# A change to a kernel

A Trainium2 kernel in Tile. Each change is traced through the code before it is run; then its result is given, and at the end why.

## The inputs

From the reference program:

~~~python
kernel_name = 'mk_sandwich_d1_jaxref_r4_2f2326'
~~~

The reference program's inputs, by name, type and shape:

~~~text
L0_attn_x: float32 [16, 512, 256]
L0_attn_Wk: float32 [256, 256]
L0_attn_Wv: float32 [256, 256]
L0_attn_Wr: float32 [256, 256]
L0_attn_Wo: float32 [256, 256]
L0_attn_spatial_decay: float32 [256]
L0_attn_spatial_first: float32 [256]
L0_attn_mix_k: float32 [256]
L0_attn_mix_v: float32 [256]
L0_attn_mix_r: float32 [256]
L0_ffn_gate_w: float32 [8, 256]
L0_ffn_gate_b: float32 [8]
L0_ffn_w1: float32 [8, 256, 256]
L0_ffn_b1: float32 [8, 256]
L0_ffn_w3: float32 [8, 256, 256]
L0_ffn_b3: float32 [8, 256]
L0_ffn_w2: float32 [8, 256, 256]
L0_ffn_b2: float32 [8, 256]
L0_ffn_ws1: float32 [512, 256]
L0_ffn_bs1: float32 [512]
L0_ffn_ws3: float32 [512, 256]
L0_ffn_bs3: float32 [512]
L0_ffn_ws2: float32 [256, 512]
L0_ffn_bs2: float32 [256]
~~~

## The kernel

This version passes the check below.

~~~python
from contextlib import ExitStack
import concourse.bass as bass
import concourse.tile as tile
from concourse import mybir
from concourse.masks import make_identity
from concourse._compat import with_exitstack
F32 = mybir.dt.float32
U32 = mybir.dt.uint32
AF = mybir.ActivationFunctionType
ALU = mybir.AluOpType
AX = mybir.AxisListType
P = 128
EPS = 1e-5
BS = 256
R_TO, R_GATE, R_END, RW = 256, 257, 258, 272
ORDERED = {
    mybir.EngineType.PE,
    mybir.EngineType.DVE,
    mybir.EngineType.Activation,
    mybir.EngineType.SP,
}
PERIOD = 10.0
START = [0.0, 10.0, 20.0, 30.0]
ROW = {'x': -7.7, 'sum': -4.7, 'sq': -3.2, 'xn': -0.7, 'pt': -0.69, 'mix': 0.8, 'r': 3.3, 'k0': 2.61, 'k1': 2.82, 'd0': 3.81, 'f0': 7.3, 'd1': 7.31, 'f1': 8.6, 'po0': 9.7, 'po1': 12.7, 'x2': 12.91, 'stc': 12.92, 'xr': 17.3, 'pu': 18.91, 'pg': 19.52, 'pc': 20.53, 'sel': 21.5, 'pl': 18.92}
ROWS = {1: {'x': -8.3, 'sum': -5.6, 'sq': -2.51, 'xn': -2.5, 'pt': -1.99, 'mix': 0.0, 'r': 5.5, 'd0': 5.51, 'f1': 9.8, 'po0': 11.4, 'po1': 12.4, 'x2': 14.11, 'stc': 14.21, 'xr': 18.1, 'pu': 20.21, 'pg': 20.33, 'pc': 20.34, 'sel': 20.35, 'pl': 20.22}, 3: {'xn': -0.1, 'pt': 0.01, 'f0': 7.0, 'd1': 7.01, 'f1': 8.3, 'po0': 11.39, 'po1': 11.4, 'x2': 11.41, 'stc': 11.42, 'xr': 16.0, 'pu': 17.61, 'sel': 21.2, 'pl': 17.92}, 0: {'x': -7.3, 'sq': -1.0, 'xn': -0.99, 'pt': -0.98, 'mix': -0.97, 'r': 6.6, 'k0': -0.29, 'k1': -0.08, 'd0': 6.61, 'f0': 6.62, 'd1': 6.63, 'f1': 7.8, 'po0': 12.59, 'po1': 12.6, 'x2': 12.71, 'stc': 12.72, 'xr': 17.6, 'pu': 19.31, 'pg': 20.32, 'pc': 21.83, 'sel': 21.84, 'pl': 19.32}, 2: {'sq': -3.51, 'xn': -3.5, 'd0': 3.71, 'f0': 5.9, 'd1': 5.91, 'f1': 7.2, 'po0': 10.6, 'po1': 11.6, 'x2': 11.61, 'stc': 12.52, 'xr': 16.6, 'pu': 16.91, 'pc': 20.23, 'sel': 21.2, 'pl': 16.92}}
CONST_AT = -4
WHOLE_AT = -4.1
X_PARTS = 2
VSTATS = 1
LEAD = 1
TURN_FIRST = True
PHASE = 0.2
BESIDE = [9, 4, 5]
EARLY = 8
LAST_BESIDE = 6
XR_COPY = 'pool'
FILL = [0.262, 0.689, 1.047, 1.217, 1.746, 4.634]
Z_AFTER = [2, 3]
K_FIRST = 1.0
K_LAST = 32.0
FINE = 0
FETCH = 4.8
FETCH_Y = 3.2
BIAS = 2.0
BLANKS_AT = 0.5
BLANKS_GAP = 1.0
GATHER = -0.1
GATHER_Z = 0.1
CONCLUDE = 1.4
PUT = 3.0
C_MK, C_MV, C_MR, C_W, C_U, C_S1, C_S3, C_END = 0, 2, 4, 6, 8, 10, 14, 18
@with_exitstack
def kernel_body(
    ctx: ExitStack,
    tc: tile.TileContext,
    x: bass.AP,
    wa: bass.AP,
    cols: bass.AP,
    gw: bass.AP,
    gb: bass.AP,
    we: bass.AP,
    bs2: bass.AP,
    ws1: bass.AP,
    ws3: bass.AP,
    ws2: bass.AP,
    out: bass.AP,
):
    nc = tc.nc
    B, T, C = x.shape
    E, _, WE = we.shape
    FS = ws1.shape[2]
    NT, NC, NS = T // P, C // P, FS // P
    F = 256
    GW = P // NT
    NF = F // P
    O_W1, O_W3, O_W2 = 0, NC * F, 2 * NC * F
    O_B2 = O_W2 + NF * C
    O_B1 = O_B2 + C
    O_B3 = O_B1 + NF
    assert O_B3 + NF == WE
    H = C // 4
    N = B * T
    full = [max(0, -((E * (BS - 1) - 2 * T * (b + 1)) // BS)) for b in range(B)]
    LEFT = (2 * N - E) // P + E - 2 * full[B - 2]
    SINGLE = E - 1
    PAIRS = -((SINGLE - LEFT) // 2)
    PSUM = bass.MemoryType.PSUM
    DRAM = bass.MemoryType.DRAM
    ENG = mybir.EngineType
    ctx.enter_context(tc.manual_schedule(engines=ORDERED))
    const = ctx.enter_context(tc.tile_pool(name="const", bufs=1))
    xp = ctx.enter_context(tc.tile_pool(name="xp", bufs=2))
    wk = ctx.enter_context(tc.tile_pool(name="wk", bufs=1))
    sm = ctx.enter_context(tc.tile_pool(name="sm", bufs=2))
    wp = ctx.enter_context(tc.tile_pool(name="wp", bufs=3 + LEAD))
    dram = ctx.enter_context(tc.tile_pool(name="dram", bufs=1, space=DRAM))
    ps = ctx.enter_context(tc.tile_pool(name="ps", bufs=8, space=PSUM))
    def bank(shape, name):
        return ps.tile(shape, F32, tag="bank", name=name)
    def rows(a):
        return a.rearrange("(t p) c -> p t c", p=P)
    def load_x(b, parts=1):
        t = xp.tile([P, NT, C], F32, tag="x", name=f"x{b}", bufs=3)
        n = NT // parts
        for i in range(parts):
            nc.sync.dma_start(out=t[:, i * n : (i + 1) * n], in_=rows(x[b])[:, i * n : (i + 1) * n])
        return t
    LAST = PAIRS + SINGLE
    STRETCH = N + BS
    NR = E * STRETCH + BS
    xbuf = dram.tile([NR, RW], F32, tag="xbuf", name="xbuf")
    ybuf = dram.tile([2 * N, C], F32, tag="ybuf", name="ybuf")
    AFTER = mybir.DependencyInfo(mybir.DependencyClass.Sync, mybir.DependencyReason.DATA)
    stored = {"x": [], "y": []}
    BEHIND = mybir.DependencyInfo(mybir.DependencyClass.NoSync, mybir.DependencyReason.DATA)
    tail = {"last": None, "stores": []}
    def pool(ins):
        for n in tail["stores"] or ([tail["last"]] if tail["last"] else []):
            tc.add_manual_dep(ins.ins, n, BEHIND, reason="order")
        tail.update(last=ins.ins.name, stores=[])
        return ins
    def store(what, ins, pooled=True):
        if pooled:
            if tail["last"]:
                tc.add_manual_dep(ins.ins, tail["last"], BEHIND, reason="order")
            tail["stores"].append(ins.ins.name)
        tc.declare_no_dep(ins.ins, group=f"{what}_stores", reason="rows of their own")
        tc.declare_no_dep(ins.ins, group=f"{what}_loads", reason="rows of their own")
        tc.add_to_no_dep_group(f"{what}_stores", ins.ins)
        stored[what].append(ins.ins.name)
    def load(what, ins, names):
        tc.add_to_no_dep_group(f"{what}_loads", ins.ins)
        for n in names:
            tc.add_manual_dep(ins.ins, n, AFTER, reason="the rows that it reads")
    xt = {0: load_x(0, X_PARTS)}
    colt = const.tile([P, C_END], F32, tag="cols", name="colt")
    nc.scalar.dma_start(out=colt, in_=cols)
    wat = []
    for i in range(4):
        t = const.tile([P, NC, C], F32, tag=f"wa{i}", name=f"wa{i}")
        nc.scalar.dma_start(out=t, in_=wa[i])
        wat.append(t)
    wkT, wvT, wrT, woT = wat
    xt[1] = load_x(1)
    ident = const.tile([P, P], F32, tag="ident", name="ident")
    make_identity(nc, ident)
    ones = const.tile([P, P], F32, tag="ones", name="ones")
    nc.vector.memset(ones, 1.0)
    before = const.tile([P, P], F32, tag="before", name="before")
    nc.gpsimd.affine_select(
        before, ones, pattern=[[1, P]], compare_op=ALU.is_gt, fill=0.0, base=0, channel_multiplier=-1
    )
    half = const.tile([P, NT], F32, tag="half", name="half")
    nc.vector.memset(half, -0.5)
    gwt = const.tile([P, NC, GW], F32, tag="gw", name="gwt")
    nc.vector.memset(gwt, 0.0)
    nc.gpsimd.dma_start(out=gwt[:, :, 0:E], in_=gw)
    gbt = const.tile([P, E], F32, tag="gb", name="gbt")
    nc.gpsimd.dma_start(out=gbt, in_=gb.to_broadcast([P, E]))
    bs2t = const.tile([P, C], F32, tag="bs2", name="bs2t")
    nc.gpsimd.dma_start(out=bs2t, in_=bs2.to_broadcast([P, C]))
    ws1t = const.tile([P, NC, FS], F32, tag="ws1", name="ws1t")
    ws3t = const.tile([P, NC, FS], F32, tag="ws3", name="ws3t")
    ws2t = const.tile([P, NS, C], F32, tag="ws2", name="ws2t")
    for t, src in ((ws1t, ws1), (ws3t, ws3), (ws2t, ws2)):
        nc.sync.dma_start(out=t, in_=src)
    consts = {}
    def the_constants():
        def counted(shape, pattern, name, by_partition=0):
            u = wk.tile(shape, U32, tag="silu", name=f"{name}_u", bufs=3)
            nc.gpsimd.iota(u, pattern=pattern, base=0, channel_multiplier=by_partition)
            f = const.tile(shape, F32, tag=name, name=name)
            nc.vector.tensor_copy(f, u)
            consts[name] = f
        counted([P, NT, 2, E], [[0, 2 * NT], [1, E]], "iota")
        counted([P, max(PAIRS, SINGLE), E], [[1, max(PAIRS, SINGLE)], [0, E]], "slot")
        counted([P, E], [[STRETCH, E]], "carry")
        counted([P, E], [[STRETCH, E]], "first")
        rest = const.tile([P, E], F32, tag="rest", name="rest")
        nc.vector.memset(rest, 0.0)
        counted([P, NT], [[2 * P, NT]], "token", 2)
        blank = const.tile([P, RW], F32, tag="blank", name="blank")
        nc.vector.memset(blank, 0.0)
        nc.vector.tensor_scalar(
            blank[:, R_TO : R_TO + 1].bitcast(U32), consts["token"][:, 0:1], float(2 * N), None, ALU.add
        )
        consts.update(rest=rest, blank=blank)
    ew = const.tile([P, NC], F32, tag="ew", name="ew")
    nc.scalar.activation(ew, colt[:, C_W : C_W + NC], AF.Exp, scale=1.0 / T)
    eu = const.tile([P, NC], F32, tag="eu", name="eu")
    nc.scalar.activation(eu, colt[:, C_U : C_U + NC], AF.Exp, scale=1.0 / T)
    def whole_weights():
        for w, c in ((wkT, C_MK), (wvT, C_MV), (wrT, C_MR)):
            m = colt[:, c + 1 : c + 2]
            f = sm.tile([P, 1], F32, tag="fac", name=f"fac{c}")
            nc.vector.tensor_scalar(f, m, -1.0, 1.0, ALU.mult, ALU.add)
            nc.vector.tensor_add(f, f, m)
            nc.vector.tensor_scalar(w[:, 1, :], w[:, 1, :], f, None, ALU.mult)
    x2s = dram.tile([B, P, NT * C], F32, tag="x2s", name="x2s")
    zs = dram.tile([B, P, NT * C], F32, tag="zs", name="zs")
    def stats(srcs, st, mv, t0=0):
        for i, s in enumerate(srcs):
            nc.vector.bn_stats(st[:, t0 + i, :], s)
            nc.vector.bn_aggr(mv[:, t0 + i, :], st[:, t0 + i, :])
    def moments(what, n=NT):
        k = f"{what[0]}{n}"
        return (
            sm.tile([P, n, 6], F32, tag=f"st_{k}", name=f"st_{what}"),
            sm.tile([P, n, 2], F32, tag=f"mv_{k}", name=f"mv_{what}"),
        )
    def scales(mean, var, what, n=NT, m=-1.0, v=1.0):
        k = f"{what[0]}{n}"
        rs = sm.tile([P, n], F32, tag=f"rs_{k}", name=f"rs_{what}")
        nb = sm.tile([P, n], F32, tag=f"nb_{k}", name=f"nb_{what}")
        pool(nc.gpsimd.tensor_scalar(rs, var, v, EPS, ALU.mult, ALU.add))
        pool(nc.gpsimd.tensor_tensor(rs, rs, half[:, 0:n], ALU.pow))
        if m != 1.0:
            pool(nc.gpsimd.tensor_scalar(nb, mean, m, None, ALU.mult))
            mean = nb
        pool(nc.gpsimd.tensor_tensor(nb, mean, rs, ALU.mult))
        return rs, nb
    def normalise(dst, src, s, t):
        rs, nb = s
        nc.scalar.activation(dst, src, AF.Identity, bias=nb[:, t : t + 1], scale=rs[:, t : t + 1])
    def transposed(src, c, name):
        p = bank([P, T], name)
        for t in range(NT):
            nc.tensor.transpose(p[:, t * P : (t + 1) * P], src[:, t, c * P : (c + 1) * P], ident)
        return p
    gs = {}
    def front(b):
        it = {}
        def sums():
            if b < VSTATS:
                it["st"], it["mv"] = moments(f"a{b}")
                stats([xt[b][:, t, :] for t in range(NT)], it["st"], it["mv"])
                it["xn"] = wk.tile([P, NT, C], F32, tag="xn", name=f"xn{b}")
                return
            xn = it["xn"] = wk.tile([P, NT, C], F32, tag="xn", name=f"xn{b}")
            sums = it["sums"] = sm.tile([P, 2, NT], F32, tag="sums", name=f"sums{b}")
            for t in range(NT):
                nc.scalar.activation(xn[:, t, :], xt[b][:, t, :], AF.Identity, accum_out=sums[:, 0, t : t + 1])
            mean = it["mean"] = sm.tile([P, NT], F32, tag="mean", name=f"mean{b}")
            pool(nc.gpsimd.tensor_scalar(mean, sums[:, 0, :], -1.0 / C, None, ALU.mult))
        def squares():
            if b < VSTATS:
                mv = it["mv"]
                it["s"] = scales(mv[:, :, 0], mv[:, :, 1], f"a{b}")
                return
            xn, sums, mean = it["xn"], it["sums"], it["mean"]
            for t in range(NT):
                nc.scalar.activation(
                    xn[:, t, :], xt[b][:, t, :], AF.Square, bias=mean[:, t : t + 1], accum_out=sums[:, 1, t : t + 1]
                )
            it["s"] = scales(mean, sums[:, 1, :], f"a{b}", m=1.0, v=1.0 / C)
        def norm():
            for t in range(NT):
                normalise(it["xn"][:, t, :], xt[b][:, t, :], it["s"], t)
        def turn():
            xn = it.pop("xn")
            p0 = it["p0"] = transposed(xn, 0, f"pt0_{b}")
            p1 = transposed(xn, 1, f"pt1_{b}")
            xx = it["xx"] = wk.tile([P, T], F32, tag="xx", name=f"xx{b}")
            pool(nc.gpsimd.memset(xx[:H, 0:1], 0.0))
            pool(nc.gpsimd.memset(xx[H:P, T - 1 : T], 0.0))
            nc.scalar.copy(xx[:H, 1:T], p0[:H, 0 : T - 1])
            nc.scalar.copy(xx[H:P, 0 : T - 1], p0[H:P, 1:T])
            x1 = it["x1"] = wk.tile([P, T], F32, tag="x1", name=f"x1_{b}")
            nc.scalar.copy(x1, p1)
        def mix():
            d = wk.tile([P, T], F32, tag="d", name=f"d{b}")
            nc.vector.tensor_tensor(d, it["p0"], it["xx"], ALU.subtract)
            it["m"] = {}
            for n, c in (("k", C_MK), ("v", C_MV), ("r", C_MR)):
                m = wk.tile([P, T], F32, tag=f"m{n}", name=f"m{n}{b}")
                nc.vector.scalar_tensor_tensor(m, d, colt[:, c : c + 1], it["xx"], ALU.mult, ALU.add)
                it["m"][n] = m
        def project(w, n, o):
            p = bank([P, T], f"p{n}{b}_{o}")
            for c, r in enumerate((it["m"][n], it["x1"])):
                nc.tensor.matmul(p, w[:, c, o * P : (o + 1) * P], r, start=(c == 0), stop=(c == NC - 1))
            return p
        def receptance():
            er = it["er"] = wk.tile([P, NC, T], F32, tag="er", name=f"er{b}")
            for o in range(NC):
                nc.scalar.activation(er[:, o, :], project(wrT, "r", o), AF.Exp, scale=-1.0)
        w = [None, None]
        def kv(o):
            def work(n):
                return wk.tile([P, T], F32, tag=f"{n}{o}", name=f"{n}{b}_{o}")
            if o == 0:
                gs[b] = wk.tile([P, NC, T], F32, tag="g", name=f"g{b}")
            ek, ekv, sa, sb = work("ek"), work("ekv"), work("sa"), work("sb")
            pk = project(wkT, "k", o)
            nc.scalar.activation(ek, pk, AF.Exp)
            pv = project(wvT, "v", o)
            nc.vector.tensor_mul(ekv, ek, pv)
            decay = ew[:, o : o + 1].to_broadcast([P, T - 1])
            for s, src in ((sb, ek), (sa, ekv)):
                pool(nc.gpsimd.memset(s[:, 0:1], 0.0))
                nc.vector.tensor_tensor_scan(s[:, 1:T], decay, src[:, 0 : T - 1], 0.0, ALU.mult, ALU.add)
            w[o] = ek, ekv, sa, sb
        def divide(o):
            ek, ekv, sa, sb = w[o]
            nc.vector.scalar_tensor_tensor(sb, ek, eu[:, o : o + 1], sb, ALU.mult, ALU.add)
            nc.vector.scalar_tensor_tensor(sb, it["er"][:, o, :], 1.0, sb, ALU.add, ALU.mult)
            nc.vector.reciprocal(sb, sb)
        def finish(o):
            ek, ekv, sa, sb = w[o]
            nc.vector.scalar_tensor_tensor(sa, ekv, eu[:, o : o + 1], sa, ALU.mult, ALU.add)
            nc.vector.tensor_mul(gs[b][:, o, :], sa, sb)
        return dict(
            sum=sums, sq=squares, xn=norm, pt=turn, mix=mix, r=receptance, k0=lambda: kv(0), k1=lambda: kv(1),
            d0=lambda: divide(0), f0=lambda: finish(0), d1=lambda: divide(1), f1=lambda: finish(1),
        )
    xTs = {}
    x2t = {}
    selected = {}
    def back(b):
        g = gs.pop(b)
        st, mv = moments(f"b{b}")
        py = []
        def wo(j):
            p = bank([P, 2, C], f"po{b}_{j}")
            for i in range(2):
                t = 2 * j + i
                for c in range(NC):
                    nc.tensor.matmul(
                        p[:, i, :], g[:, c, t * P : (t + 1) * P], woT[:, c, :], start=(c == 0), stop=(c == NC - 1)
                    )
                py.append(p[:, i, :])
            stats(py[2 * j :], st, mv, 2 * j)
        wo(0)
        yield
        wo(1)
        s = scales(mv[:, :, 0], mv[:, :, 1], f"b{b}")
        yield
        x2 = x2t[b] = xp.tile([P, NT, C], F32, tag="x2", name=f"x2_{b}")
        for j in range(0, NT, 2):
            for t in (j, j + 1):
                normalise(x2[:, t, :], py[t], s, t)
            pool(nc.gpsimd.tensor_tensor(x2[:, j : j + 2], x2[:, j : j + 2], xt[b][:, j : j + 2], ALU.add))
        del xt[b]
        yield
        st, mv = moments(f"c{b}")
        stats([x2[:, t, :] for t in range(NT)], st, mv)
        s = scales(mv[:, :, 0], mv[:, :, 1], f"c{b}")
        yield
        if b < B - 2:
            nc.sync.dma_start(out=x2s[b], in_=x2t.pop(b).rearrange("p t c -> p (t c)"))
        xr = []
        for k in range(2):
            r = wk.tile([P, NT, RW], F32, tag=f"xr{k}", name=f"xr{k}_{b}")
            pool(nc.gpsimd.memset(r[:, :, R_END:], 0.0))
            if k == 0:
                for t in range(NT):
                    normalise(r[:, t, 0:C], x2[:, t, :], s, t)
            pool(
                nc.gpsimd.tensor_scalar(
                    r[:, :, R_TO].bitcast(U32), consts["token"], float(2 * T * b + k), None, ALU.add
                )
            )
            xr.append(r)
        yield
        xT = wk.tile([P, NC, T], F32, tag="xT", name=f"xT{b}", bufs=8)
        nc.scalar.copy(xT[:, 0, :], transposed(xr[0], 0, f"pu0_{b}"))
        nc.scalar.copy(xT[:, 1, :], transposed(xr[0], 1, f"pu1_{b}"))
        if XR_COPY == "dve":
            nc.vector.tensor_copy(xr[1][:, :, 0:C], xr[0][:, :, 0:C])
        elif XR_COPY == "pool":
            pool(nc.gpsimd.tensor_copy(xr[1][:, :, 0:C], xr[0][:, :, 0:C]))
        else:
            for t in range(NT):
                normalise(xr[1][:, t, 0:C], x2[:, t, :], s, t)
        xTs[b] = xT
        yield
        pl = bank([P, P], f"pl{b}")
        for c in range(NC):
            for t in range(NT):
                nc.tensor.matmul(
                    pl[t * GW : (t + 1) * GW, :],
                    gwt[:, c, :],
                    xT[:, c, t * P : (t + 1) * P],
                    start=(c == 0),
                    stop=(c == NC - 1),
                )
        lg = wk.tile([P, P], F32, tag="lg", name=f"lg{b}")
        nc.scalar.copy(lg, pl)
        yield
        pg = bank([P, NT, GW], f"pg{b}")
        nc.tensor.transpose(pg.rearrange("p t e -> p (t e)"), lg, ident)
        def small(n, k=E, dt=F32):
            return sm.tile([P, NT, k], dt, tag=n, name=f"{n}{b}")
        sc, top, idx, idf = small("sc"), small("top"), small("idx", 8, U32), small("idf", 2)
        nc.vector.tensor_tensor(sc, pg[:, :, 0:E], gbt[:, None, :].to_broadcast([P, NT, E]), ALU.add)
        for t in range(NT):
            nc.vector.max(top[:, t, :], sc[:, t, :])
            nc.vector.max_index(idx[:, t, :], top[:, t, :], sc[:, t, :])
        nc.vector.tensor_copy(idf, idx[:, :, 0:2])
        hot = sm.tile([P, NT, 2, E], F32, tag="hot", name=f"hot{b}")
        nc.vector.tensor_tensor(
            hot, consts["iota"], idf[:, :, :, None].to_broadcast([P, NT, 2, E]), ALU.is_equal
        )
        both, row = small("both"), small("row")
        nc.vector.tensor_add(both, hot[:, :, 0, :], hot[:, :, 1, :])
        mine = sm.tile([P, E], F32, tag="mine", name=f"mine{b}")
        nc.vector.tensor_reduce(mine, both.rearrange("p t e -> p e t"), AX.X, ALU.add)
        nc.vector.tensor_sub(sc, top, top[:, :, 0:1].to_broadcast([P, NT, E]))
        nc.scalar.activation(sc, sc, AF.Exp)
        yield
        carry, rest = consts["carry"], consts["rest"]
        pc = bank([P, 2, E], f"pc{b}")
        nc.tensor.matmul(pc[:, 0, :], before, mine, start=True, stop=True)
        nc.tensor.matmul(pc[:, 1, :], ones, mine, start=True, stop=True)
        tot = small("tot", 1)
        nc.vector.tensor_reduce(tot, sc, AX.X, ALU.add)
        nc.vector.reciprocal(tot, tot)
        for k in range(2):
            nc.vector.tensor_mul(xr[k][:, :, R_GATE : R_GATE + 1], sc[:, :, k : k + 1], tot)
        nc.vector.tensor_add(row[:, 0, :], carry, pc[:, 0, :])
        for t in range(NT - 1):
            nc.vector.tensor_add(row[:, t + 1, :], row[:, t, :], both[:, t, :])
        nc.vector.tensor_mul(hot, hot, row[:, :, None, :].to_broadcast([P, NT, 2, E]))
        pos = small("pos", 2)
        nc.vector.tensor_reduce(pos, hot, AX.X, ALU.add)
        place = small("place", 2, U32)
        nc.vector.tensor_copy(place, pos)
        nc.vector.tensor_add(carry, carry, pc[:, 1, :])
        nc.vector.tensor_add(rest, rest, pc[:, 1, :])
        for t in range(NT):
            for k in range(2):
                i = nc.gpsimd.indirect_dma_start(
                    out=xbuf[:, :],
                    out_offset=bass.IndirectOffsetOnAxis(ap=place[:, t, k : k + 1], axis=0),
                    in_=xr[k][:, t, :],
                    in_offset=None,
                )
                store("x", i)
        yield
        select(b)
        yield
    def select(b):
        last = b == B - 1
        selected[b] = []
        if not last:
            if full[b] > (full[b - 1] if b else 0):
                some_blocks(b, BS, full[b] - (full[b - 1] if b else 0), 0, BS)
        else:
            some_blocks(b, BS, PAIRS, P - 1, P)
            nc.vector.tensor_scalar(consts["rest"], consts["rest"], 0.0, None, ALU.max)
            some_blocks(b, P, SINGLE, P - 1, P)
        names = stored["x"]
        for i in selected[b]:
            i["names"] = names
        if selected[b]:
            stored["x"] = []
    def some_blocks(b, size, S, more, part):
        last = part < BS
        rest, first, slot = consts["rest"], consts["first"], consts["slot"]
        bits = size.bit_length() - 1
        def tiny(n, shape=(P, E), dt=F32):
            return sm.tile(list(shape), dt, tag=f"sel_{n}_{shape[1]}", name=f"sel_{n}{b}_{size}")
        nbu, nb, C_, Cx, low = tiny("nbu", dt=U32), tiny("nb"), tiny("c"), tiny("cx"), tiny("low", (P, E + 1))
        if more:
            nc.vector.tensor_scalar(nb, rest, float(more), None, ALU.add)
            nc.vector.tensor_copy(nbu, nb)
        else:
            nc.vector.tensor_copy(nbu, rest)
        if last and size == BS:
            oddu, odd, every = tiny("oddu", dt=U32), tiny("odd"), tiny("every", (P, 1))
            nc.vector.tensor_scalar(oddu, nbu, bits - 1, 1, ALU.logical_shift_right, ALU.bitwise_and)
            nc.vector.tensor_copy(odd, oddu)
            nc.vector.tensor_reduce(every, odd, AX.X, ALU.add)
            nc.vector.tensor_scalar(every, every, float(E), None, ALU.is_equal)
        nc.vector.tensor_scalar(nbu, nbu, bits, None, ALU.logical_shift_right)
        nc.vector.tensor_copy(nb, nbu)
        if last and size == BS:
            nc.vector.tensor_add(nb[:, E - 1 : E], nb[:, E - 1 : E], every)
        nc.vector.tensor_tensor_scan(C_, ones[:, 0:E], nb, 0.0, ALU.mult, ALU.add)
        nc.vector.tensor_sub(Cx, C_, nb)
        bb = tiny("bb")
        nc.vector.scalar_tensor_tensor(bb, Cx, -float(size), first, ALU.mult, ALU.add)
        ge, gx = tiny("ge", (P, S, E)), tiny("gx", (P, S, E))
        def over(a):
            return a[:, None, :].to_broadcast([P, S, E])
        nc.vector.tensor_tensor(ge, over(C_), slot[:, 0:S, :], ALU.is_le)
        nc.vector.tensor_tensor(gx, over(Cx), slot[:, 0:S, :], ALU.is_le)
        nc.vector.tensor_sub(gx, gx, ge)
        nc.vector.tensor_mul(gx, gx, over(bb))
        at = tiny("at", (P, S, 2))
        nc.vector.tensor_reduce(at[:, :, 0:1], gx, AX.X, ALU.add)
        nc.vector.scalar_tensor_tensor(
            at[:, :, 0:1], slot[:, 0:S, 0:1], float(size), at[:, :, 0:1], ALU.mult, ALU.add
        )
        if last:
            nc.vector.scalar_tensor_tensor(
                at[:, :, 0:1], ge[:, :, E - 1 : E], float(E * STRETCH), at[:, :, 0:1], ALU.mult, ALU.add
            )
            nc.vector.tensor_scalar(at[:, :, 0:1], at[:, :, 0:1], float(E * STRETCH), None, ALU.min)
        nc.vector.tensor_reduce(at[:, :, 1:2], ge[:, :, 0 : E - 1], AX.X, ALU.add)
        atu = tiny("atu", (P, S, 2), U32)
        nc.vector.tensor_copy(atu, at)
        if size == BS:
            nc.vector.memset(low[:, 0:1], 0.0)
            nc.vector.tensor_scalar(low[:, 1:], C_, float(S), None, ALU.min)
            nc.vector.tensor_sub(nb, low[:, 1:], low[:, 0:E])
            nc.vector.scalar_tensor_tensor(first, nb, float(size), first, ALU.mult, ALU.add)
            nc.vector.scalar_tensor_tensor(rest, nb, -float(size), rest, ALU.mult, ALU.add)
        selected[b] += [dict(atu=atu, s=s, n=size // P) for s in range(S)]
    free = {}
    def blanks(e):
        if e == 0:
            free["row"] = sm.tile([P, E], U32, tag="free", name="free")
            nc.vector.tensor_copy(free["row"], consts["carry"])
        n = (T + BS) // P
        row = nc.sync.value_load(free["row"][0:1, e : e + 1], min_val=0, max_val=NR - n * P)
        i = nc.sync.dma_start(
            out=rows(xbuf[bass.ds(row, n * P), :]),
            in_=consts["blank"][:, None, :].to_broadcast([P, n, RW]),
        )
        tc.declare_no_dep(i.ins, group="x_stores", reason="rows that no token took")
        tc.declare_no_dep(i.ins, group="x_loads", reason="rows that no block has")
    def block_load(item):
        atu, s, q, n = item["atu"], item["s"], item["q"], item["n"]
        row = nc.sync.value_load(atu[0:1, s, 0:1], min_val=0, max_val=NR - BS)
        e = nc.sync.value_load(atu[0:1, s, 1:2], min_val=0, max_val=E - 1)
        xg = wp.tile([P, 2, R_END], F32, tag="xg", name=f"xg{q}", bufs=4 + LEAD)[:, 0:n]
        load("x", nc.sync.dma_start(out=xg, in_=rows(xbuf[bass.ds(row, n * P), 0:R_END])), item["names"])
        w = wp.tile([P, WE], F32, tag="we", name=f"we{q}")
        nc.sync.dma_start(out=w, in_=we[bass.ds(e, 1)].rearrange("o p w -> (o p) w"))
        return dict(item, w=w, xg=xg)
    def block_turn(i):
        q, xg, n = i["q"], i["xg"], i["n"]
        p = bank([P, NC, n * P], f"px{q}")
        for c in range(NC):
            for t in range(n):
                nc.tensor.transpose(p[:, c, t * P : (t + 1) * P], xg[:, t, c * P : (c + 1) * P], ident)
        i["xgT"] = wp.tile([P, NC, n * P], F32, tag="xgT", name=f"xgT{q}", bufs=2)
        nc.scalar.copy(i["xgT"], p)
    def block_hidden(i):
        q, w, xgT, n = i["q"], i["w"], i["xgT"], i["n"]
        h = wp.tile([P, NF, n * P], F32, tag="he", name=f"he{q}", bufs=2)
        s = wk.tile([P, NF, n * P], F32, tag="silu", name=f"sil{q}", bufs=3)
        pp = []
        for a, o in (("a", O_W1), ("b", O_W3)):
            p = bank([P, NF, n * P], f"p{a}{q}")
            for f in range(NF):
                for c in range(NC):
                    k = o + c * F + f * P
                    nc.tensor.matmul(p[:, f, :], w[:, k : k + P], xgT[:, c, :], start=(c == 0), stop=(c == NC - 1))
            pp.append(p)
        for f in range(NF):
            nc.scalar.activation(s[:, f, :], pp[0][:, f, :], AF.Silu, bias=w[:, O_B1 + f : O_B1 + f + 1])
        for f in range(NF):
            nc.vector.scalar_tensor_tensor(
                h[:, f, :], pp[1][:, f, :], w[:, O_B3 + f : O_B3 + f + 1], s[:, f, :], ALU.add, ALU.mult
            )
        i["h"] = h
    def block_out(i):
        q, w, xg, h, n = i["q"], i["w"], i["xg"], i["h"], i["n"]
        p = bank([P, n, C], f"pq{q}")
        for t in range(n):
            for f in range(NF):
                k = O_W2 + f * C
                nc.tensor.matmul(
                    p[:, t, :], h[:, f, t * P : (t + 1) * P], w[:, k : k + C], start=(f == 0), stop=(f == NF - 1)
                )
        y = wp.tile([P, 2, C], F32, tag="ye", name=f"ye{q}", bufs=3)[:, 0:n]
        nc.vector.tensor_tensor(y, p, w[:, None, O_B2 : O_B2 + C].to_broadcast([P, n, C]), ALU.add)
        i["y"] = y
    def block_store(i):
        y, xg = i["y"], i["xg"]
        for t in range(i["n"]):
            nc.scalar.mul(y[:, t, :], y[:, t, :], xg[:, t, R_GATE : R_GATE + 1])
        for t in range(i["n"]):
            j = nc.gpsimd.indirect_dma_start(
                out=ybuf[:, :],
                out_offset=bass.IndirectOffsetOnAxis(ap=xg[:, t, R_TO : R_TO + 1].bitcast(U32), axis=0),
                in_=y[:, t, :],
                in_offset=None,
                bounds_check=2 * N - 1,
                oob_is_err=False,
            )
            store("y", j)
    pipe = []
    def push(item):
        pipe.insert(0, None)
        late = (pipe[1 + LEAD :] + [None] * 4)[:4]
        if late[3] is not None:
            block_store(late[3])
        if late[0] is not None and TURN_FIRST:
            block_turn(late[0])
        if late[2] is not None:
            block_out(late[2])
        if late[0] is not None and not TURN_FIRST:
            block_turn(late[0])
        if late[1] is not None:
            block_hidden(late[1])
        if item is not None:
            pipe[0] = block_load(item)
        del pipe[4 + LEAD :]
    def shared(b, take, tags=("hs0", "hs1")):
        xT = xTs.pop(b)
        h = []
        for f in range(NS):
            if f % 2 == 0:
                two = wk.tile([P, 2, T], F32, tag=tags[f // 2], name=f"hs{b}_{f}")
                h += [two[:, 0, :], two[:, 1, :]]
            pp = []
            for n, w in (("a", ws1t), ("b", ws3t)):
                p = bank([P, T], f"hs{b}_p{n}{f}")
                for c in range(NC):
                    nc.tensor.matmul(
                        p, w[:, c, f * P : (f + 1) * P], xT[:, c, :], start=(c == 0), stop=(c == NC - 1)
                    )
                pp.append(p)
            s = wk.tile([P, T], F32, tag="silu", name=f"hs{b}_s{f}", bufs=3)
            nc.scalar.activation(s, pp[0], AF.Silu, bias=colt[:, C_S1 + f : C_S1 + f + 1])
            nc.vector.scalar_tensor_tensor(
                h[f], pp[1], colt[:, C_S3 + f : C_S3 + f + 1], s, ALU.add, ALU.mult
            )
            yield
        for j in range(NT // 2):
            p = bank([P, 2, C], f"pz{b}_{j}")
            for i in range(2):
                t = 2 * j + i
                for f in range(NS):
                    nc.tensor.matmul(
                        p[:, i, :], h[f][:, t * P : (t + 1) * P], ws2t[:, f, :], start=(f == 0), stop=(f == NS - 1)
                    )
            take(b, j, p)
            yield
    def spilled():
        z = {}
        def take(b, j, p):
            if j == 0:
                z[b] = xp.tile([P, NT, C], F32, tag="z", name=f"z{b}", bufs=1)
            nc.vector.tensor_tensor(
                z[b][:, 2 * j : 2 * j + 2, :], p, bs2t[:, None, :].to_broadcast([P, 2, C]), ALU.add
            )
            if j == NT // 2 - 1:
                nc.sync.dma_start(out=zs[b], in_=z.pop(b).rearrange("p t c -> p (t c)"))
        return take
    HOMES = (
        [("x", f"m{n}", f"{a}0") for n, a in (("r", "ek"), ("k", "ekv"), ("v", "sa"))]
        + [(f"xr{k}", n, a) for k, n, a in ((0, "d", "sb0"), (1, "xx", "ek1"))]
        + [("we", None, a) for a in ("ekv1", "sa1", "sb1")]
    )
    WAYS = len(HOMES)
    fetched = {}
    in_use = {}
    def fetch(i):
        b, j, z, k = i["b"], i["j"], i["z"], i["k"] % WAYS
        assert k not in in_use
        in_use[k] = i
        n = f"{b}_{j}"
        cs = slice(2 * j * C, (2 * j + 2) * C)
        home, other, a = HOMES[k]
        if home == "we":
            both = wp.tile([P, WE], F32, tag="we", name=f"in{n}")
            ys, x2 = both[:, 0 : 4 * C], both[:, 4 * C : 6 * C]
        elif home == "x":
            ys = xp.tile([P, NT, C], F32, tag="x", name=f"in{n}", bufs=3).rearrange("p t c -> p (t c)")
            x2 = None
        else:
            ys = wk.tile([P, NT * RW], F32, tag=home, name=f"in{n}")[:, 0 : 4 * C]
            x2 = None
        if b in x2t:
            i["x2"] = x2t[b][:, 2 * j : 2 * j + 2, :]
        else:
            if x2 is None:
                x2 = wk.tile([P, 2 * C], F32, tag=other, name=f"inx{n}")
            nc.sync.dma_start(out=x2, in_=x2s[b][:, cs])
            i["x2"] = x2.rearrange("p (t c) -> p t c", t=2)
        acc = wk.tile([P, 2 * C], F32, tag=a, name=f"acc{n}")
        if z:
            nc.sync.dma_start(out=acc, in_=zs[b][:, cs])
        i["acc"] = acc.rearrange("p (t c) -> p t c", t=2)
        i["ys"] = ys.rearrange("p (t k c) -> p t k c", t=2, k=2)
    def fetch_experts(i):
        b, j = i["b"], i["j"]
        mine = ybuf[2 * T * b : 2 * T * (b + 1), :].rearrange("(t p k) c -> p t k c", p=P, k=2)
        load("y", nc.sync.dma_start(out=i["ys"], in_=mine[:, 2 * j : 2 * j + 2]), stored["y"])
    def add_bias(i):
        if not i["z"]:
            y = i["ys"][:, :, 0, :]
            pool(nc.gpsimd.tensor_tensor(y, y, bs2t[:, None, :].to_broadcast([P, 2, C]), ALU.add))
    def gather(i):
        acc, ys, n = i["acc"], i["ys"], f"d{i['b']}_{i['j']}"
        parts = 2 if i["fine"] else 1
        i["s"] = []
        for p in range(parts):
            ts = slice(p * 2 // parts, (p + 1) * 2 // parts)
            nc.vector.tensor_add(acc[:, ts], i.get("pz", acc)[:, ts], ys[:, ts, 0, :])
            nc.vector.tensor_add(acc[:, ts], acc[:, ts], ys[:, ts, 1, :])
            w = f"{n}_{p}"
            st, mv = moments(w, 2 // parts)
            stats([acc[:, t, :] for t in range(ts.start, ts.stop)], st, mv)
            i["s"].append(scales(mv[:, :, 0], mv[:, :, 1], w, 2 // parts))
    def conclude(i):
        acc, b, j = i["acc"], i["b"], i["j"]
        if not i["fine"]:
            for t in range(2):
                normalise(acc[:, t, :], acc[:, t, :], i["s"][0], t)
            pool(nc.gpsimd.tensor_tensor(acc, acc, i["x2"], ALU.add))
            return
        for t in range(2):
            normalise(acc[:, t, :], acc[:, t, :], i["s"][t], 0)
            nc.vector.tensor_add(acc[:, t, :], acc[:, t, :], i["x2"][:, t, :])
            nc.sync.dma_start(out=rows(out[b])[:, 2 * j + t], in_=acc[:, t, :])
    def put(i):
        b, j = i["b"], i["j"]
        if not i["fine"]:
            nc.sync.dma_start(out=rows(out[b])[:, 2 * j : 2 * j + 2], in_=i["acc"])
        del in_use[i["k"] % WAYS]
    take = spilled()
    ahead = []
    begun = 0
    asked = []
    late = 0
    count = 0
    def shared_step():
        nonlocal begun, late
        if not ahead:
            if not xTs:
                late += 1
                return
            g = shared(begun, take)
            begun += 1
            ahead.extend([lambda: next(g)] * (NS + NT // 2))
        ahead.pop(0)()
        if late:
            late -= 1
            shared_step()
    def block_step():
        asked.pop(0)()
    STEPS = NS + NT // 2
    todo = []
    def at(time, what):
        todo.append((time, len(todo), what))
    def in_order():
        for _, _, what in sorted(todo, key=lambda i: i[:2]):
            what()
        todo.clear()
    def choose(b, step):
        nonlocal count
        next(step)
        for i in selected[b]:
            asked.append(lambda i=dict(i, q=count): push(i))
            count += 1
    def get_x(b):
        xt[b] = load_x(b)
    BACK = ("po0", "po1", "x2", "stc", "xr", "pu", "pl", "pg", "pc", "sel")
    def begin(b):
        n = len(START)
        return START[b] if b < n else START[-1] + PERIOD * (b - n + 1)
    done = 0
    for b in range(B):
        when = dict(ROW, **ROWS.get(b, {}))
        if b > 1:
            at(begin(b) + when["x"], lambda b=b: get_x(b))
        for n, step in front(b).items():
            at(begin(b) + when[n], step)
        steps = []
        def back_step(b=b, steps=steps):
            if not steps:
                steps.append(back(b))
            next(steps[0])
        for n in BACK[:-1]:
            at(begin(b) + when[n], back_step)
        at(begin(b) + when["sel"], lambda b=b, steps=steps: choose(b, steps[0]))
        if b < B - 1:
            n = BESIDE[b] if b < len(BESIDE) else -(-(STEPS * EARLY - done) // (B - 1 - b))
            done += n
            k = full[b] - (full[b - 1] if b else 0)
            m = n + k
            for i in range(m):
                new = (i + 1) * n // m > i * n // m
                t = begin(b) + when["sel"] + (i + PHASE) * (begin(b + 1) - begin(b)) / m
                at(t, shared_step if new else block_step)
    for i in range(LAST_BESIDE):
        at(begin(B - 1) + ROW["po0"] + (i + 0.5) * (ROW["sel"] - ROW["po0"]) / LAST_BESIDE, shared_step)
    def blank_block():
        i = nc.sync.dma_start(
            out=rows(xbuf[E * STRETCH :, :]),
            in_=consts["blank"][:, None, :].to_broadcast([P, BS // P, RW]),
        )
        store("x", i, False)
    at(begin(B // 2), blank_block)
    for e in range(E):
        at(begin(B - 2) + ROW["sel"] + BLANKS_AT + e * BLANKS_GAP, lambda e=e: blanks(e))
    at(CONST_AT, the_constants)
    at(WHOLE_AT, whole_weights)
    in_order()
    assert count == full[B - 2] + LAST
    pushes = LAST + 4 + LEAD
    def last_push(n):
        if n >= LAST:
            asked.append(lambda: push(None))
        block_step()
    for n in range(pushes):
        at(n - pushes, lambda n=n: last_push(n))
    for t in FILL:
        at(t - pushes, shared_step)
    rows_done = -(-(STEPS * EARLY + LAST_BESIDE + len(FILL)) // STEPS)
    left = B - rows_done
    assert STEPS * rows_done == STEPS * EARLY + LAST_BESIDE + len(FILL)
    def other(i):
        b, tags = i
        return shared(b, keep, tags)
    outs = {}
    def keep(b, j, p):
        outs[b, j]["pz"] = p
    steps = []
    z_at = {}
    for r in range(left):
        for f in range(NS):
            steps.append((r, f))
            if r and f in Z_AFTER:
                steps.append((r - 1, NS + Z_AFTER.index(f)))
    steps += [(left - 1, NS), (left - 1, NS + 1)]
    gens = {}
    def tail_step(r):
        if r not in gens:
            gens[r] = shared(rows_done + r, keep, (("hs0", "hs1"), ("xn", "er"))[r % 2])
        next(gens[r])
    halves = []
    for n, (r, f) in enumerate(steps):
        at(n, lambda r=r: tail_step(r))
        if f >= NS:
            halves.append((n, dict(b=rows_done + r, j=f - NS, z=False)))
    kept = [(b, j) for b in range(rows_done) for j in range(NT // 2)]
    for i, (b, j) in enumerate(kept):
        halves.append((K_FIRST + (K_LAST - K_FIRST) * i / (len(kept) - 1), dict(b=b, j=j, z=True)))
    halves.sort(key=lambda h: h[0])
    slots = []
    for k, (n, i) in enumerate(halves):
        i.update(k=k, fine=k >= len(halves) - FINE)
        outs[i["b"], i["j"]] = i
        free = slots[k - WAYS] + PUT + 0.001 if k >= WAYS else 0.0 if HOMES[k][0] == "we" else -1e9
        slots.append(n)
        at(max(n - FETCH, free), lambda i=i: fetch(i))
        at(max(n - FETCH_Y, free, 0.001) + 0.001, lambda i=i: fetch_experts(i))
        at(max(n - BIAS, free, 0.001) + 0.002, lambda i=i: add_bias(i))
        at(n + (GATHER_Z if not i["z"] else GATHER), lambda i=i: gather(i))
        at(n + CONCLUDE, lambda i=i: conclude(i))
        at(n + PUT, lambda i=i: put(i))
    in_order()
    assert not ahead and not asked and not late and not in_use
def kernel(**inputs):
    import numpy as np
    import concourse.bacc as bacc
    from concourse.bass_utils import run_bass_kernel_spmd
    a = {n: np.asarray(v) for n, v in inputs.items()}
    at = {n[len("L0_attn_") :]: v for n, v in a.items() if n.startswith("L0_attn_")}
    ff = {n[len("L0_ffn_") :]: v for n, v in a.items() if n.startswith("L0_ffn_")}
    def stationary(w):
        w = np.swapaxes(w, -1, -2)
        w = w.reshape(*w.shape[:-2], w.shape[-2] // P, P, w.shape[-1])
        return np.ascontiguousarray(np.swapaxes(w, -3, -2))
    def columns(v):
        return v.reshape(-1, P).T
    def rows_of(v):
        return np.swapaxes(v.reshape(v.shape[0], -1, P), 1, 2)
    E = ff["w1"].shape[0]
    arrays = {
        "x": np.ascontiguousarray(at["x"]),
        "wa": np.stack([stationary(at[n]) for n in ("Wk", "Wv", "Wr", "Wo")]),
        "cols": np.ascontiguousarray(
            np.concatenate(
                [
                    columns(v)
                    for v in (
                        at["mix_k"], at["mix_v"], at["mix_r"], at["spatial_decay"], at["spatial_first"],
                        ff["bs1"], ff["bs3"],
                    )
                ],
                axis=1,
            )
        ),
        "gw": stationary(ff["gate_w"]),
        "gb": ff["gate_b"].reshape(1, -1),
        "we": np.ascontiguousarray(
            np.concatenate(
                [
                    stationary(ff["w1"]).reshape(E, P, -1),
                    stationary(ff["w3"]).reshape(E, P, -1),
                    stationary(ff["w2"]).reshape(E, P, -1),
                    np.broadcast_to(ff["b2"][:, None, :], (E, P, ff["b2"].shape[1])),
                    rows_of(ff["b1"]),
                    rows_of(ff["b3"]),
                ],
                axis=2,
            )
        ),
        "bs2": ff["bs2"].reshape(1, -1),
        "ws1": stationary(ff["ws1"]),
        "ws3": stationary(ff["ws3"]),
        "ws2": stationary(ff["ws2"]),
    }
    nc = bacc.Bacc("TRN2", target_bir_lowering=False, num_devices=1)
    args = [
        nc.dram_tensor(f"in_{n}", v.shape, mybir.dt.from_np(v.dtype), kind="ExternalInput").ap()
        for n, v in arrays.items()
    ]
    args.append(nc.dram_tensor("out", at["x"].shape, F32, kind="ExternalOutput").ap())
    with tile.TileContext(nc) as tc:
        kernel_body(tc, *args)
    r = run_bass_kernel_spmd(nc, [{f"in_{n}": v for n, v in arrays.items()}], core_ids=[0])
    return r.results[0]["out"]
~~~

## The check

Each version is built for the chip and then run in the instruction-level simulator with its race detector on. The run must end, and the outputs must be finite and agree with the reference within bounds. A version can fail by a data race, a semaphore race, a deadlock, NaN or inf, wrong values, a read of memory that it has not written, or a refusal by the build. The simulator fills memory that was never written with NaN and refuses most reads of bytes that still belong to an earlier tile. Tile gives a tile its slot at its first write; tiles of one tag take their slots in the order in which the code first writes them, while other ready work may be reordered; a deadlock over slots is found when the kernel is built. The race detector takes semaphore waits and drains, with what follows from them, as order. Queue order serves between TensorE's matmuls and transposes, except in the row-tile case below; on another engine it does not order a compute instruction's write after an earlier compute instruction's read, whatever the distance. It also counts as data races, when nothing orders them, two engines on one PSUM bank and 32-partition quadrant, reads included; two matmuls from different row tiles of one tiling mode into one bank and quadrant; and two Pool instructions in which different Q7 cores both read or both write the same 16 partitions, the cores being counted from each operand's start partition. A wait on an engine's compute instruction covers its earlier compute instructions. Most reads of SBUF or PSUM bytes last written under another tensor's name are refused, padding included.

## Change 1, to the kernel above

~~~diff
--- before.py
+++ after.py
@@ -304,11 +304,10 @@
             ek, ekv, sa, sb = w[o]
             nc.vector.scalar_tensor_tensor(sb, ek, eu[:, o : o + 1], sb, ALU.mult, ALU.add)
             nc.vector.scalar_tensor_tensor(sb, it["er"][:, o, :], 1.0, sb, ALU.add, ALU.mult)
-            nc.vector.reciprocal(sb, sb)
         def finish(o):
             ek, ekv, sa, sb = w[o]
             nc.vector.scalar_tensor_tensor(sa, ekv, eu[:, o : o + 1], sa, ALU.mult, ALU.add)
-            nc.vector.tensor_mul(gs[b][:, o, :], sa, sb)
+            pool(nc.gpsimd.tensor_tensor(gs[b][:, o, :], sa, sb, ALU.divide))
         return dict(
             sum=sums, sq=squares, xn=norm, pt=turn, mix=mix, r=receptance, k0=lambda: kv(0), k1=lambda: kv(1),
             d0=lambda: divide(0), f0=lambda: finish(0), d1=lambda: divide(1), f1=lambda: finish(1),
~~~

### Trace

1. The diff in order.
 - `divide(o)`: removes `nc.vector.reciprocal(sb, sb)`, a DVE read and write of tag `sb0` or `sb1`, `[P, T]` F32.
 - `finish(o)`: the DVE `tensor_mul` into `gs[b][:, o, :]` becomes `pool(nc.gpsimd.tensor_tensor(gs[b][:, o, :], sa, sb, ALU.divide))`. The same three SBUF buffers are touched, now from Pool and linked into the `tail` chain. No tag, shape, index or PSUM bank changes.

2. Arithmetic. After `divide`, sb = (er + 1)·(ek·eu + sb). The old result was sa·(1/sb); the new one is sa/sb, with numerator first and denominator second. Could another reader still expect the reciprocal? `w[o]` is unpacked only in `divide` and `finish`, so sb is read nowhere else. Column 0 of sb comes from the memset 0.0 plus ek·eu, then times (1 + er), so it is positive like the others. Only rounding changes.

3. Legality. `sa`, `sb` and `gs[b]` all come from `wk`, an SBUF pool, so the Trainium skill's rule that GpSimd cannot touch PSUM is not met. All three are F32, start at partition 0 and are `[P, T]`. Is divide accepted on Pool? `scales` already puts `ALU.pow` through the same `tensor_tensor` form on Pool. The Trainium skill does not list ALU ops for Pool, so a small doubt about the op stays.

4. Cross-engine reads. `finish` writes `sa` on DVE with `scalar_tensor_tensor`, and `divide` writes `sb` on DVE; Pool then reads both. `wo` on PE reads `g[:, c, ...]`, now written by Pool. All are ordinary tile accesses outside any `declare_no_dep` group, so Tile generates semaphores for DVE to Pool and Pool to PE. Does the NoSync edge from `pool` replace a needed wait? In `scales`, `rs` is written by one chained Pool instruction and read by the next under the same edge; the edge adds order and withdraws no tracked dependency.

5. Slot of `g` (bufs 1). Its first write is now the Pool divide in `finish(0)`. The former tile's last reader is `wo(1)` of the preceding row.
 - b=1: f0 is at 10 + 7.3 = 17.3; `po1` of row 0 is at 12.6.
 - b=2: f0 is at 25.9; `po1` of row 1 is at 10 + 12.4 = 22.4.
 - b=3: f0 is at 37.0; `po1` of row 2 is at 31.6.
 - Later rows: f0 is at begin + 7.3, against the previous row's begin + 12.7, which is begin + 2.7.
 The old reader always comes first, so no write waits on later code.

6. Slots of `sa` and `sb` (bufs 1). The next row's first write is the Pool memset `s[:, 0:1]` in `kv`, chained after the divide. Row 0 has f1 at 7.8 and row 1 has k0 at 12.61; row 1 has f1 at 19.8 and row 2 has k0 at 22.61; row 2 ends at 27.2 and row 3 starts `kv` at 32.61. A default row ends at begin + 8.6, before the next begin + 2.61. This is a Pool read followed by a Pool write under a new tile; the release depends on all accessors of the old tile, which include the divide. The DVE scan that fills columns 1 to T−1 has the same release in front of it.

7. Could the Pool chain close a cycle? `pool` ties each instruction to the previous chained one or to the stores after it, in code order. DVE, PE, Activation and SP are also in code order. The divide needs DVE writes coded before it, and PE needs the divide at `po0`: row 1 has f1 at 19.8 and `po0` at 21.4; row 3 has 38.3 and 41.39; a default row has 8.6 and 9.7. Every edge points forward, including those through scatters of an earlier row, whose `xr` and `place` are produced earlier. No cycle forms.

8. Pool neighbours. The divide's operands start at partition 0, so core k holds partitions 16k to 16k+15. The only offset Pool operand is the memset `xx[H:P, ...]`, which writes another tile; `sa`, `sb` and `g` are touched on Pool only from partition 0. Among `sa`, `sb` and `g` this is closed by those start partitions; the memset's cores 0 to 3 write partitions 64 to 127, as the divide's cores 4 to 7 do, so that pair needs an order, likely a wait from Tile.

9. Tail. `fetch` reuses `sa0`, `sb0`, `sa1` and `sb1` for `acc`, in the second `in_order`, after every front has been emitted. A DMA or DVE first write there waits on the Pool readers through the release. Tag `g` is not reused.

10. Forecast: a pass is expected. The riskiest new access is the Pool read of `sa` and `sb` before the next row's memset, closed by the release covering all accessors and by the times in step 6. The remaining risk is a build refusal of divide on Pool.

Verdict before the run: it passes the check (chance of passing: 83 in 100).

### Result

The version was refused by the build.

~~~text
AssertionError: tensor_tensor on nc.gpsimd: divide with in0 dt.float32, in1 dt.float32 and out dt.float32 has no Pool-engine datapath: with a floating-point out the Pool engine runs only pow, or add, subtract and mult on floating-point inputs (neuron-cc: NCC_IBIR766 "the Pool engine only supports pow/add/subtract/mult for float TensorTensor", or NCC_IXCG966 / NCC_IXCG083 when in0 is a 32- or 64-bit integer); use nc.vector.tensor_tensor
  line 793, in kernel_body: in_order()
  line 742, in in_order: what()
  line 313, in <lambda>: d0=lambda: divide(0), f0=lambda: finish(0), d1=lambda: divide(1), f1=lambda: finish(1),
  line 310, in finish: pool(nc.gpsimd.tensor_tensor(gs[b][:, o, :], sa, sb, ALU.divide))
~~~

## Trying a fix

The message refuses `divide` on `nc.gpsimd` with `in0`, `in1` and `out` all float32: with a floating-point out, Pool runs only pow, or add, subtract and mult. Steps 3 and 10 of the trace left this open. The traceback ends in `finish`, on the line that the change rewrote with `ALU.divide`; the same line serves both o = 0 and o = 1, and no other printed Pool call uses divide. A repair has to put the division where it is supported, as `sb` now holds the plain denominator. Restoring `reciprocal` and multiplying on Pool would also do, but would bring back the instruction that the change removed and its extra rounding. The message itself names `nc.vector.tensor_tensor`, so the single division `sa / sb` stays and only its engine changes, the `pool` link going with it.

~~~diff
--- before.py
+++ after.py
@@ -308,5 +308,5 @@
             ek, ekv, sa, sb = w[o]
             nc.vector.scalar_tensor_tensor(sa, ekv, eu[:, o : o + 1], sa, ALU.mult, ALU.add)
-            pool(nc.gpsimd.tensor_tensor(gs[b][:, o, :], sa, sb, ALU.divide))
+            nc.vector.tensor_tensor(gs[b][:, o, :], sa, sb, ALU.divide)
         return dict(
             sum=sums, sq=squares, xn=norm, pt=turn, mix=mix, r=receptance, k0=lambda: kv(0), k1=lambda: kv(1),
~~~

The division leaves Pool, so the refused pair of engine and operation is gone. The DVE instruction reads `sa` and `sb` and writes `gs[b]` exactly where the passing kernel's `tensor_mul` did, so tile releases, waits and the `tail` chain return to that form; no tag or space changes. Column 0 of `sb` is positive. What remains is a small risk that the DVE division is refused or handled differently; rounding alone should stay within bounds. Chance of passing: 93 in 100.

The patched version was refused by the build.

~~~text
DOES NOT COMPILE: (TensorTensor: I-260)Source Kernel "kernel:"File "kernel.py",line 310 [INTERNAL_ERROR] [NCC_IXCG966] Instruction engine check failed (DVE)
 6# 0x000055C69C80559B in bin/walrus_driver
[cut]
~~~

### A second try, on top of the first

The first try cleared the Pool assertion, but its patch fell short: it trusted the first message's hint about `nc.vector.tensor_tensor`. The new message is cut after its stack. Its code NCC_IXCG966, "Instruction engine check failed (DVE)", for TensorTensor I-260, points to line 310, the `ALU.divide` line in `finish`. So two-tensor division is refused on DVE in code generation, as it was on Pool by the assertion. The passing kernel inverted `sb` with `nc.vector.reciprocal` and then multiplied. The repair has to use operations that both checks accept. The deletion of `reciprocal` is therefore a fault of the change and that line returns. The last product can still go to Pool, which the first message allows as mult on float inputs and which `scales` already uses, so the change's move off DVE is kept, with its `pool` link.

~~~diff
--- before.py
+++ after.py
@@ -305,8 +305,9 @@
             nc.vector.scalar_tensor_tensor(sb, ek, eu[:, o : o + 1], sb, ALU.mult, ALU.add)
             nc.vector.scalar_tensor_tensor(sb, it["er"][:, o, :], 1.0, sb, ALU.add, ALU.mult)
+            nc.vector.reciprocal(sb, sb)
         def finish(o):
             ek, ekv, sa, sb = w[o]
             nc.vector.scalar_tensor_tensor(sa, ekv, eu[:, o : o + 1], sa, ALU.mult, ALU.add)
-            nc.vector.tensor_tensor(gs[b][:, o, :], sa, sb, ALU.divide)
+            pool(nc.gpsimd.tensor_tensor(gs[b][:, o, :], sa, sb, ALU.mult))
         return dict(
             sum=sums, sq=squares, xn=norm, pt=turn, mix=mix, r=receptance, k0=lambda: kv(0), k1=lambda: kv(1),
~~~

Both operations already build elsewhere in the kernel, and sa · (1/sb) is the passing arithmetic. Tile tracks DVE to Pool for `sa` and `sb`, and Pool to PE for `gs[b]`; steps 5 to 7 of the trace cover the slots and the order. The new risk is in the run: a Pool read of `sa` and `sb` precedes the next row's Pool memsets, and the added Pool work stands beside the memset of `xx[H:P]`, whose start partition differs. The release guards the first, and the second likely gets a wait from Tile, so a pass is likely. Chance of passing: 87 in 100.

The patched version passed the check.

The pass confirms that DVE `reciprocal(sb, sb)` followed by a Pool `ALU.mult` builds and runs with values within bounds and no reported race or slot deadlock; the patched version was not run on a chip. The patch cures the fault. It gives up the removal of the reciprocal but keeps the product on Pool, in the `tail` chain. No other printed line needs mending.

## Why change 1 failed

The deciding rule comes from the build's messages: whether a float TensorTensor is accepted depends on the ALU operation together with the engine. Pool's limit rules out a `tensor_tensor` divide with a floating-point out. The second refusal gives the companion rule: code generation rejects the same division on the Vector engine too. Before the change these lines were safe because the quotient was formed by `nc.vector.reciprocal` and a `tensor_mul`, so no two-tensor divide was issued on either engine.

On a chip. The build refuses this version, so no program exists and nothing reaches a chip.

The trace in hindsight. Step 3 went wrong. It asked "Is divide accepted on Pool?" and answered that `scales` "already puts `ALU.pow` through the same `tensor_tensor` form on Pool". That assumed that one accepted ALU operation vouches for another, though legality depends on the operation together with the engine and the dtypes. It noted "a small doubt", and step 10 named a build refusal of divide as the remaining risk, yet the forecast stayed a pass. Step 5 has a slip that decides nothing: for b=4 the previous row is row 3, whose `po1` is at 11.4, not 12.7, so the old reader comes even earlier.

The printed code gave a warning: every other Pool `tensor_tensor` uses pow, mult or add, and the original formed this quotient with `reciprocal` and `tensor_mul` on the Vector engine. That suggests the limit without proving it; the rule itself had to be known.

The refused build never reached the slot, chain and tail findings of steps 4 to 9. The patched version has the same Pool access in `finish`, with mult for divide, and its pass agrees with them.

To carry over. When a floating-point `tensor_tensor` moves to Pool, check its exact ALU operation with its dtypes: by the message only pow, or add, subtract and mult on floating-point inputs, build with a floating-point out. An accepted `ALU.pow` does not vouch for `ALU.divide`. Nor does a message's pointer to `nc.vector.tensor_tensor` vouch for it: the build refused the float divide there as well, while a `reciprocal` and a product built.
